# A change to a kernel

A Trainium2 kernel in raw Bass. Each change is traced through the code before it is run; then its result is given, and at the end why.

## The inputs

From the reference program:

~~~python
kernel_name = 'mk_conv_seq_d4_conv_nchw128_r2_268997'
~~~

The reference program's inputs, by name, type and shape:

~~~text
x: float32 [8, 64, 32, 32]
L0_conv_qkv_w: float32 [192, 64]
L0_conv_proj_w: float32 [64, 64]
L0_conv_attn_gn_g: float32 [64]
L0_conv_attn_gn_b: float32 [64]
L0_conv_he_dw_w: float32 [192, 1, 3, 3]
L0_conv_he_gn1_g: float32 [192]
L0_conv_he_gn1_b: float32 [192]
L0_conv_he_pw_w: float32 [192, 192]
L0_conv_he_gn2_g: float32 [192]
L0_conv_he_gn2_b: float32 [192]
L0_conv_alpha: float32 [1]
L0_conv_ffn_w1: float32 [128, 64]
L0_conv_ffn_gn1_g: float32 [128]
L0_conv_ffn_gn1_b: float32 [128]
L0_conv_ffn_w2: float32 [64, 128]
L0_conv_ffn_gn2_g: float32 [64]
L0_conv_ffn_gn2_b: float32 [64]
L1_conv_conv1_w: float32 [64, 64, 3, 3]
L1_conv_add1_w: float32 [64, 64, 3, 3]
L1_conv_bn1_g: float32 [64]
L1_conv_bn1_b: float32 [64]
L1_conv_conv2_w: float32 [64, 64, 3, 3]
L1_conv_add2_w: float32 [64, 64, 3, 3]
L1_conv_bn2_g: float32 [64]
L1_conv_bn2_b: float32 [64]
L2_conv_w1: float32 [64, 64, 3, 3]
L2_conv_w2: float32 [64, 64, 3, 3]
L2_conv_gamma1: float32 [64]
L2_conv_beta1: float32 [64]
L2_conv_mean1: float32 [64]
L2_conv_var1: float32 [64]
L2_conv_gamma2: float32 [64]
L2_conv_beta2: float32 [64]
L2_conv_mean2: float32 [64]
L2_conv_var2: float32 [64]
L3_conv_rb_w1: float32 [64, 64, 3, 3]
L3_conv_rb_b1: float32 [64]
L3_conv_rb_bn1: float32 [4, 64]
L3_conv_rb_w2: float32 [64, 64, 3, 3]
L3_conv_rb_b2: float32 [64]
L3_conv_rb_bn2: float32 [4, 64]
L3_conv_off_w: float32 [54, 64, 3, 3]
L3_conv_off_b: float32 [54]
L3_conv_dc_w: float32 [64, 64, 3, 3]
L3_conv_dc_b: float32 [64]
L3_conv_bn1: float32 [4, 64]
L3_conv_cv2_w: float32 [64, 64, 1, 1]
L3_conv_bn2: float32 [4, 64]
~~~

## The kernel

This version passes the check below. Parts that the changes do not touch are left out, as marked.

~~~python
from contextlib import ExitStack
import numpy as np
import concourse.bass as bass
from concourse import mybir
F32 = mybir.dt.float32
BF16 = mybir.dt.bfloat16
I32 = mybir.dt.int32
ALU = mybir.AluOpType
ACT = mybir.ActivationFunctionType
AX = mybir.AxisListType
ds = bass.ds
B, CH, H, W = 8, 64, 32, 32
HALVES = 2
NB = B // HALVES
PX = H * W
HP, WP = H + 2, W + 2
TAPS = 9
BANK = 512
NBANK = NB * PX // BANK
HW2 = H // 2
NTOK = HW2 * HW2
HEADS, HD = 8, 8
TOPK = NTOK // 2
ROUNDS = 3
AIM = TOPK - 4 * ROUNDS
STEP = 0.0085
TAKEN = -1.0e30
MAGIC = 12582912.0
LEVELS = 15.0
DG = 2
CG = CH // DG
TP = H + 2
NENT = TP * TP
TILES = PX // 128
STEPS = TILES * HALVES
GK = DG * TAPS
CHUNK = 2
SLOTS = 3
NJ, NI = 4, 16
CHAIN = [(0, 1)] * 4
COST_DVE, COST_CHAIN, COST_ACT = 1.2, 2.66, 1.9
# ... lines 42 to 66 left out
def constants():
# ... lines 68 to 81 left out
    one = [((slot[None] == NI * half[:, None] + i) * -2.0) for i in range(NI)]
    c["slots"] = np.tile(np.arange(8 * ROUNDS), 4)[None].repeat(128, 0)
# ... lines 84 to 104 left out
SMALL = ["ident", "mean8", "mean4", "sum8", "mean_pair", "half_nat", "half_perm", "head", "slots", "adder_out",
         "adder_x", "to_nat"]
GRIDS = ["grid_y", "grid_x", "grid_base"]
def halves(ap):
    return ap.rearrange("(c one) -> c one", one=1)
class Stats:
    def __init__(self, sem, sb, name, m, ps):
        self.m, self.ps, self.n = m, ps, 0
        self.to_pe, self.from_pe = sem(name + "_to_pe"), sem(name + "_from_pe")
        self.to_act, self.from_act = sem(name + "_to_act"), sem(name + "_from_act")
        self.mv = sb(name + "_mv", [128, m, 2])
        self.mean, self.dev, self.var = (sb(name + x, [128, m]) for x in ("_mean", "_dev", "_var"))
        self.scale, self.bias = sb(name + "_scale", [128, m]), sb(name + "_bias", [128, m])
        self.eps = None
# ... lines 119 to 142 left out
    def pe(self, t, m, matrix, n=0):
        t.wait_ge(self.to_pe, 2 * n + 1)
        t.matmul(self.ps[:, 0:m], matrix, self.mv[:, 0:m, 0], start=True, stop=True).then_inc(self.from_pe, 1)
        t.wait_ge(self.to_pe, 2 * n + 2)
        t.matmul(self.ps[:, 64:64 + m], matrix, self.var[:, 0:m], start=True, stop=True).then_inc(self.from_pe, 1)
    def act(self, a, m, n=0):
        a.wait_ge(self.to_act, n + 1)
        a.activation(self.var[:, 0:m], self.dev[:, 0:m], ACT.Sqrt).then_inc(self.from_act, 1)
def program(nc, A, C, out):
    tables = [nc.dram_tensor(f"neighbours{b}", [HALVES * DG * NENT, 4 * CG], F32).ap() for b in range(NB)]
    outer = ExitStack()
    with outer:
        def osb(n, s, d=F32):
            return outer.enter_context(nc.sbuf_tensor(n, s, d))
        K = {n: osb("c_" + n, [128, C[n].shape[1]]) for n in SMALL}
        X = osb("X", [128, NB * PX])
        XP = osb("XP", [128, NB, HP, WP])
        PS = outer.enter_context(nc.psum_tensor("PS", [128, NBANK, BANK], F32))
        P2 = osb("P2", [128, NB, HP, WP])
        RAW2 = osb("RAW2", [64, 2, 128, TAPS])
        BNV = osb("BNV", [128, 4])
# ... lines 164 to 172 left out
        def px_bank(t, k):
            return t[:, k // 2, 16 * (k % 2):16 * (k % 2) + 16, :]
        def patch(t, k, tap):
            y = 16 * (k % 2) + tap // 3
            return t[:, k // 2, y:y + 16, tap % 3:tap % 3 + W]
        def bank(k):
            return PS[:, k, :]
        def bank2(k):
            return PS[:, k, :].rearrange("p (y x) -> p y x", x=W)
        def phase(fn, recycle=False):
            with ExitStack() as st:
                def sb(n, s, d=F32):
                    return st.enter_context(nc.sbuf_tensor(f"{fn.__name__}_{n}", s, d))
                def sem(n):
                    if recycle:
                        recycled.append(nc.alloc_semaphore(name=f"{fn.__name__}_{n}"))
                        return recycled[-1]
                    return st.enter_context(nc.semaphore(f"{fn.__name__}_{n}"))
# ... lines 191 to 197 left out
        LL = lay0.enter_context(nc.sbuf_tensor("LL", [128, NB * NTOK], F32))
        HI = lay0.enter_context(nc.sbuf_tensor("HI", [128, 3, NB, HW2 + 2, HW2 + 2], F32))
        W0 = lay0.enter_context(nc.sbuf_tensor("W0", [128, 17, 128], F32))
        V0 = lay0.enter_context(nc.sbuf_tensor("V0", [128, 24], F32))
# ... lines 202 to 206 left out
        DW = lay0.enter_context(nc.sbuf_tensor("DW", [128, 3, NB, HW2, HW2], F32))
        HE = lay0.enter_context(nc.sbuf_tensor("HE", [128, 3, TAPS], F32))
        def v0(name, rep):
            o, n = vec[name]
            return V0[:, o:o + n].unsqueeze(2).broadcast_to([128, n, rep])
        V12t = lay0.enter_context(nc.sbuf_tensor("V12", [128, 4, 3, NB], F32))
        V12 = {n: V12t[:, i, :, :].rearrange("p s b -> p (s b)") for i, n in enumerate(("g", "b", "g2", "b2"))}
        VFt = lay0.enter_context(nc.sbuf_tensor("VF", [128, 2, 2, NB], F32))
        VF = {n: VFt[:, i, :, :].rearrange("p s b -> p (s b)") for i, n in enumerate("gb")}
        atn = ExitStack()
        outer.enter_context(atn)
        def asb(n, shape, d=F32):
            return atn.enter_context(nc.sbuf_tensor(n, shape, d))
        GROUPS = NB * HEADS
        qk_all = asb("qk", [128, 2, (NB + 1) * NTOK])
        VT = asb("VT", [128, NB * HALVES, HEADS, 2, HD + 1])
        VTf = VT[:, :, :, :, :].rearrange("p a b c d -> p (a b c d)")
        SUMS = asb("SUMS", [128, GROUPS, 2, 2, HD + 1])
        START = asb("START", [128, 4 * GROUPS])
        SLOPE = asb("SLOPE", [128, 4 * GROUPS])
        NEXT = asb("NEXT", [128, 4 * GROUPS])
        COUNT = asb("COUNT", [128, 4 * GROUPS])
        REDO = asb("REDO", [128, 1], I32)
        def attention(st, sb, sem):
# ... lines 231 to 246 left out
            KT = sb("KT", [128, NB, 2, 128])
            COV = sb("COV", [128, NB, 128])
            QCQ = sb("QCQ", [128, NB * NTOK])
            ksum = sb("ksum", [128, NB])
            KM = sb("KM", [128, NB, HALVES * HEADS])
# ... lines 252 to 257 left out
                    def load(dst, src, done=loads):
                        sp.dma_start(dst, src).then_inc(done, 16)
                        (nload if done is loads else nvec)[0] += 16
# ... lines 261 to 282 left out
                    def load(dst, src):
                        a.dma_start(dst, src).then_inc(raws, 16)
                        nraw[0] += 16
# ... lines 286 to 303 left out
                def _(g):
                    g.memset(HI[:, :, :, :, :], 0.0)
                    g.memset(XP[:, :, :, :], 0.0)
                    g.memset(BIAS3[:, :], 0.0)
                    g.memset(VT[:, :, :, :, :], 1.0)
                    g.drain().then_inc(ll_done, 1)
# ... lines 310 to 438 left out
                    def by_group(t, b):
                        return t[:, 32 * b:32 * b + 32].rearrange("p (h n) -> p h n", n=2)
                    def by_tile(k, b):
                        return PS[:, k, 32 * b:32 * b + 32].rearrange("p (n h) -> p h n", n=2)
# ... lines 443 to 468 left out
        def attend(st, sb, sem, exact):
# ... lines 470 to 474 left out
            S = sb("S", [128, 4, NTOK])
            WK = sb("WK", [128, 4, NTOK])
            E = sb("E", [128, 4, NTOK])
            EW = sb("EW", [128, 4, NTOK])
            minus = sb("minus", [128, 128])
            PT = sb("PT", [128, 4, NTOK])
            IND = sb("IND", [128, 4, NTOK])
# ... lines 482 to 495 left out
            SUMSf = SUMS[:, :, :, :, :].rearrange("p g a n d -> p (g a n d)")
            def flat(t):
                return t[:, :, :].rearrange("p u n -> p (u n)")
            with nc.Block() as blk:
                if exact:
                    @blk.sync
                    def _(sp):
                        sp.drain()
                    @blk.gpsimd
                    def _(g):
                        g.drain()
# ... lines 507 to 525 left out
                        def load(dst, src):
                            sp.dma_start(dst, src).then_inc(ahead, 16)
                            n[0] += 16
# ... lines 529 to 561 left out
                def _(a):
                    def queries(g):
                        for par in range(2):
                            b, hh = (g >> 3), (g & 7)
                            a.activation(stage[:, par, :, :], qk_all[:, 0, ds(b * NTOK, NTOK)]
                                         .rearrange("p (t n) -> p t n", t=2), ACT.Copy,
                                         scale=K["head"][:, ds(hh * 2 + par, 1)])
                        a.drain().then_inc(staged, 1)
                    def take_scores(g):
                        a.wait_ge(s_ps, g + 1)
                        a.activation(flat(S), PS[:, 0:2, :].rearrange("p a f -> p (a f)"), ACT.Copy,
                                     scale=float(HD) ** -0.5)
                        if not exact:
                            a.activation(neg[:, :], START[:, ds(g * 4, 4)], ACT.Copy, scale=-1.0)
                            a.drain()
                            for u in range(4):
                                a.activation(signs[:, u, :], S[:, u, :], ACT.Sign, bias=neg[:, u:u + 1],
                                             accum_out=above[:, u:u + 1])
                        a.drain().then_inc(s_sb, 1)
                    def exponentials(g):
                        a.activation(flat(E), flat(S), ACT.Exp)
                        a.drain()
                    def finish(g, left):
# ... lines 585 to 587 left out
                        a.wait_ge(pt_ps, g + 1)
                        a.activation(flat(PT), PS[:, 2:4, :].rearrange("p a f -> p (a f)"), ACT.Copy).then_inc(pt_sb, 1)
                        if left >= 1:
                            exponentials(g + 1)
# ... lines 592 to 613 left out
                    def scores(g):
                        t.wait_ge(staged, g + 1)
                        for par in range(2):
                            for nt in range(2):
                                mm = t.matmul(PS[:, par, NTOK * nt:NTOK * nt + NTOK], stage[:, par, nt, :],
                                              qk_all[:, 1, ds((g >> 3) * NTOK, NTOK)], start=True, stop=True)
                        mm.then_inc(s_ps, 1)
                    def turn(g):
                        t.wait_ge(e_done, g + 2)
                        for u in range(4):
                            for mt in range(2):
                                c = 256 * (u % 2) + 128 * mt
                                tok = slice(128 * mt, 128 * mt + 128)
                                t.matmul(PS[:, 2 + u // 2, c:c + 128], E[:, u, tok], K["ident"][:, :],
                                         start=True, stop=False)
                                mm = t.matmul(PS[:, 2 + u // 2, c:c + 128], EW[:, u, tok], minus[:, :],
                                              start=False, stop=True)
                        mm.then_inc(pt_ps, 1)
                    def values(g):
                        t.wait_ge(pt_sb, g + 1)
                        for par in range(2):
                            for nt in range(2):
                                u = 2 * par + nt
                                for mt in range(2):
                                    mm = t.matmul(PS[:, 4, D1 * u:D1 * u + D1], PT[:, u, 128 * mt:128 * mt + 128],
                                                  VTf[:, ds(g * 4 * D1 + (2 * par + mt) * D1, D1)],
                                                  start=(mt == 0), stop=(mt == 1))
                        mm.then_inc(o_ps, 1)
# ... lines 642 to 705 left out
                    def select(g):
                        v.wait_ge(s_sb, g + 1)
                        v.memset(mark[:, 0:1], 0.0)
                        if exact:
                            v.wait_ge(e_done, g + 1)
                            v.memset(mark[:, 1:2], 0.0)
                            take_all(g)
                        else:
                            take_above(g)
                        v.sem_inc(p_done, 1)
                    v.tensor_scalar(minus[:, :], K["ident"][:, :], -1.0, None, ALU.mult)
# ... lines 717 to 732 left out
        def top_k(st, sb, sem):
            attend(st, sb, sem, exact=False)
        phase(top_k)
        def top_k_exact(st, sb, sem):
            attend(st, sb, sem, exact=True)
# ... lines 738 to 741 left out
        def high_bands(st, sb, sem):
            at_ps, at_sb, pr_ps, o_done = (sem(n) for n in ("at_ps", "at_sb", "pr_ps", "o_done"))
            AO = sb("AO", [128, NB * NTOK])
            Y = sb("Y", [128, NB, NTOK])
            O = sb("O", [128, 2, GROUPS, 2, HD])
# ... lines 747 to 756 left out
            def stats(v, t):
                for m in range(12):
                    v.bn_stats(st6[:, m, :], t[:, m // NB, m % NB, :])
                v.drain()
                for m in range(12):
                    v.bn_aggr(gn.mv[:, m, :], st6[:, m, :])
# ... lines 763 to 829 left out
                def _(a):
                    a.wait_ge(at_ps, 1)
                    a.activation(AO[:, :], PS[:, 0:2, :].rearrange("p a f -> p (a f)"), ACT.Copy).then_inc(at_sb, 1)
                    gn.act(a, 12)
                    a.wait_ge(silu_in, 1)
                    for m in range(12):
                        a.activation(act[:, m // NB, m % NB, :], dwf[:, m // NB, m % NB, :], ACT.Silu,
                                     scale=gn.scale[:, m:m + 1], bias=gn.bias[:, m:m + 1])
                    a.drain().then_inc(silu_done, 1)
                    gnp.act(a, NB)
                    gn.act(a, 12, n=1)
# ... lines 841 to 942 left out
        def l1(n, s):
            return lay1.enter_context(nc.sbuf_tensor(n, s, F32))
        WC = [l1(f"WC{i}", [128, TAPS, 128]) for i in range(2)]
        AW = [l1(f"AW{i}", [128, TAPS, CH]) for i in range(2)]
        AN = [l1(f"AN{i}", [128, TAPS, CH]) for i in range(2)]
        WSUM = [l1(f"WSUM{i}", [128, 128]) for i in range(2)]
        def block_weights(v, dst, ps9, masks, cols=CH):
            for h in range(HALVES):
                v.tensor_scalar(dst[:, :, 64 * h:64 * h + cols], ps9, K[masks][:, h:h + 1], None, ALU.mult)
# ... lines 952 to 957 left out
                def _(sp):
                    sp.dma_start(sign[:, :], C["adder_sign"]).then_inc(loads, 16)
                    sp.wait_ge(loads, 16)
                @blk.gpsimd
                def _(g):
                    g.wait_ge(w_ps, 4)
                    g.memset(P2[:, :, :, :], 0.0)
                    g.drain()
                @blk.tensor
                def _(t):
                    for q in range(4):
                        for tap in range(TAPS):
                            mm = t.matmul(PS[:, 2 * q + tap // 8, 64 * (tap % 8):64 * (tap % 8) + 64],
                                          RAW1[:, q, :, tap], K["ident"][0:64, 0:64], start=True, stop=True)
                        mm.then_inc(w_ps, 1)
# ... lines 973 to 996 left out
        class Quantiser:
            def __init__(self, sem, spare):
                self.big, self.rcp = spare[0:64, 0, 0:2], spare[:, 0, 4:6]
                self.row = spare[0:1, 1, 0:128].rearrange("p (a b) -> p a b", a=2)
                self.top, self.one = spare[0:1, 1, 128:130], spare[0:1, 2, 0:128]
                self.tanh, self.one_set, self.m_sb, self.m_ps, self.q_sb, self.w_ps = (
                    sem("q_" + n) for n in ("tanh", "one_set", "m_sb", "m_ps", "q_sb", "w_ps"))
            def act(self, a):
                for i in range(2):
                    a.activation(RAW2[:, i, :, :], RAW2[:, i, :, :], ACT.Tanh)
                a.drain().then_inc(self.tanh, 1)
            def gpsimd(self, g):
                g.memset(self.one, 1.0)
                g.drain().then_inc(self.one_set, 1)
            def dve(self, v):
                v.wait_ge(self.tanh, 1)
                for i in range(2):
                    v.tensor_reduce(self.big[:, i:i + 1], RAW2[:, i, :, :], AX.XY, ALU.max,
                                    apply_absolute_value=True)
                v.drain().then_inc(self.m_sb, 1)
                v.wait_ge(self.m_ps, 1)
                v.tensor_copy(self.row.rearrange("p a b -> p (a b)"), PS[0:1, NBANK - 1, 0:128])
                v.drain()
                v.tensor_reduce(self.top, self.row, AX.X, ALU.max)
                v.drain().then_inc(self.m_sb, 1)
                v.wait_ge(self.m_ps, 2)
# ... lines 1023 to 1026 left out
                for f, g, p, q in ((None, 0.5, ALU.mult, ALU.add), (LEVELS, MAGIC, ALU.mult, ALU.add),
                                   (MAGIC, 2.0, ALU.subtract, ALU.mult), (LEVELS, None, ALU.subtract, None)):
                    for i in range(2):
                        t = RAW2[:, i, :, :]
                        s = self.rcp[0:64, i:i + 1] if f is None else f
                        if g is None:
                            v.tensor_scalar(t, t, s, None, p)
                        else:
                            v.tensor_scalar(t, t, s, g, p, q)
                    v.drain()
                v.drain().then_inc(self.q_sb, 1)
            def pe_before(self, t, k):
                if k == 2:
                    t.wait_ge(self.m_sb, 1)
                    for i in range(2):
                        mm = t.matmul(PS[0:1, NBANK - 1, 64 * i:64 * i + 64], self.big[:, i:i + 1],
                                      K["ident"][0:64, 0:64], start=True, stop=True)
                    mm.then_inc(self.m_ps, 1)
                elif k == 4:
# ... lines 1046 to 1051 left out
            def pe_turn(self, t):
                for i in range(2):
                    for tap in range(TAPS):
                        mm = t.matmul(PS[:, 4 + 2 * i + tap // 8, 64 * (tap % 8):64 * (tap % 8) + 64],
                                      RAW2[:, i, :, tap], K["ident"][0:64, 0:64], start=True, stop=True)
                mm.then_inc(self.w_ps, 1)
            def dve_weights(self, v):
                v.wait_ge(self.w_ps, 1)
                for i, w in enumerate((W1, W2)):
                    block_weights(v, w, PS[:, 4 + 2 * i:6 + 2 * i, :].rearrange("p a (t o) -> p (a t) o", o=CH)
                                  [:, 0:TAPS, :], "half_nat")
                v.drain()
        def adder_layer(layer, src):
            def run(st, sb, sem):
                CP = sb("CP", [128, NB, HP, WP])
                Z = sb("Z", [128, SLOTS, NJ, CHUNK * PX])
                BOX = P2[:, :, 1:H + 1, 1:W + 1]
                SO_all = XP[:, :, :, :].rearrange("p b y x -> p (b y x)")
                rowsum = SO_all[:, 0:NB * HP * W].rearrange("p (b y x) -> p b y x", b=NB, x=W)
                SO = SO_all[:, 0:NB * PX]
# ... lines 1072 to 1074 left out
                ready, c_ps, c_sb, box = sem("ready"), sem("c_ps"), sem("c_sb"), sem("box")
                quantiser = None if layer else Quantiser(sem, Z[:, SLOTS - 1, 0:3, :])
                z_dve, z_act = sem("z_dve"), sem("z_act")
                z_free = [sem(f"z_free{i}") for i in range(SLOTS)]
                s_ps, s_sb, normed, nat_ps, border = (sem(n) for n in ("s_ps", "s_sb", "normed", "nat_ps", "border"))
                CBANK = CHUNK * PX // BANK
# ... lines 1081 to 1085 left out
                def made(ch, ty, r, engine):
                    return ty * mine[engine][-1] + (ch * 3 * mine[engine][-1] + mine[engine][r])
                def use(ch, ty, r):
                    n = len(rows[r % SLOTS::SLOTS])
                    return ty * n + (ch * 3 * n + r // SLOTS + 1)
                def seen(ch, ty, tx):
                    return CP[:, CHUNK * ch:CHUNK * ch + CHUNK, ds(ty, H), tx:tx + W]
                def z(r, j):
                    return Z[:, r % SLOTS, j, :].rearrange("p (b y x) -> p b y x", b=CHUNK, y=H)
                def weight(ty, tx, j, i):
                    return ds(ty * 3 * CH + (tx * CH + NI * j + i), 1)
                with nc.Block() as blk:
# ... lines 1098 to 1119 left out
                    def _(t):
                        for slot in range(SLOTS):
                            t.sem_inc(z_free[slot], 1)
                        for k in range(NBANK):
                            if quantiser:
# ... lines 1125 to 1133 left out
                        for ch in range(NB // CHUNK):
                            banks = range(CBANK * ch, CBANK * ch + CBANK)
                            t.wait_ge(c_sb, CBANK * ch + CBANK)
                            for k in banks:
                                t.matmul(bank(k), WSUM[layer][:, :], ones[:, :].broadcast_to([128, BANK]),
                                         start=True, stop=False, skip_group_check=True)
                            with t.Fori(0, 3, 1) as ty:
# ... lines 1141 to 1163 left out
                    def _(a):
# ... lines 1165 to 1172 left out
                        for ch in range(NB // CHUNK):
                            with a.Fori(0, 3, 1) as ty:
                                for r, row in enumerate(rows):
                                    maps = [(j, i, taps[0]) for j, (i, taps, e) in enumerate(row) if e == "act"]
                                    if not maps:
                                        continue
# ... lines 1179 to 1187 left out
                        if not layer:
                            a.wait_ge(normed, 1)
                            for b in range(NB):
                                a.activation(P2[:, b, 1:H + 1, 1:W + 1],
                                             SO[:, PX * b:PX * b + PX].rearrange("p (y x) -> p y x", y=H), ACT.Relu,
                                             scale=gn.scale[:, 0:1], bias=gn.bias[:, 0:1])
                            a.drain()
                    @blk.vector
                    def _(v):
# ... lines 1197 to 1201 left out
                        for ch in range(NB // CHUNK):
                            with v.Fori(0, 3, 1) as ty:
                                for r, row in enumerate(rows):
                                    maps = [(j, i, taps) for j, (i, taps, e) in enumerate(row) if e == "dve"]
                                    if not maps:
                                        continue
                                    v.wait_ge(z_free[r % SLOTS], use(ch, ty, r))
                                    for j, i, taps in maps:
                                        op = v.tensor_scalar(z(r, j), seen(ch, ty, taps[0]),
                                                             AWf[:, weight(ty, taps[0], j, i)], 0.0,
                                                             ALU.subtract, ALU.max)
                                    for j, i, taps in maps:
                                        for tx in taps[1:]:
                                            v.drain()
                                            for b in range(CHUNK):
# ... lines 1217 to 1249 left out
        def l3(n, s, d=F32):
            return lay3.enter_context(nc.sbuf_tensor(n, s, d))
        INV2, SHIFT2 = l3("INV2", [128, 2]), l3("SHIFT2", [128, 2])
        WB = [l3(f"WB{i}", [128, TAPS, 128]) for i in range(3)]
        INV, SHIFT = l3("INV", [128, 4]), l3("SHIFT", [128, 4])
        DC = l3("DC", [128, 5, CH])
        CV2 = l3("CV2", [128, 1, 128])
        AP = l3("AP", [128, NB, HP, WP], BF16)
        T1 = P2
        NG = STEPS * GK
        GR = l3("GR", [128, 3, NG])
        def sampler(st, sb, sem):
            STAGES = 7
            AT_STEP = {0: 0, 1: 1, 3: 2, 4: 3, 6: 4, 7: 5, 8: 6}
            RING = 4
            ws = ("rb_w1", "rb_w2", "off_w")
            G = [sb(f"G{i}", [128, GK, 4 * CG]) for i in range(RING)]
            VAL = sb("VAL", [128, 2, GK, CG])
            VT = sb("VT", [128, 2, 5, 128])
            Y = sb("Y", [128, 2, BANK])
            U = sb("U", [128, 2, BANK])
            T = sb("T", [128, PX])
            H2, OFF = sb("H2", [128, PX]), sb("OFF", [128, PX])
            HT, OT = sb("HT", [128, TILES, 128]), sb("OT", [128, TILES, 128])
            pos, low, above = sb("pos", [128, 2, NG]), sb("low", [128, 2, NG]), sb("above", [128, 2, NG])
            whole = sb("whole", [128, 2, NG], I32)
            mask = sb("mask", [128, STEPS, GK])
            IDX = sb("IDX", [128, 2, STEPS, GK], I32)
            W4 = sb("W4", [128, 2, STEPS, GK, 4])
            raw = [G[i][0:64, :, :].rearrange("p k f -> p (k f)")[:, 0:128 * TAPS].rearrange("p (c t) -> p c t", t=TAPS)
                   for i in range(3)]
            rest = G[3][0:64, :, :].rearrange("p k f -> p (k f)")
            rawdc = rest[:, 0:CH * TAPS].rearrange("p (c t) -> p c t", t=TAPS)
            dcs = rest[:, CH * TAPS:2 * CH * TAPS].rearrange("p (k c) -> p k c", c=CG)
            rawcv = rest[:, 2 * CH * TAPS:2 * CH * TAPS + 128]
            root2, root3 = sb("root2", [128, 2]), sb("root3", [128, 4])
            loads, gridded, cleared, root, rooted, split, w_ps, w_sb, scaled = (
                sem(n) for n in ("loads", "gridded", "cleared", "root", "rooted", "split", "w_ps", "w_sb", "scaled"))
            NLOAD = 16 * (1 + HALVES * (len(ws) + 1))
            quant_ps, quant_sb, acts, layer2_ps, layer2 = (
                sem(n) for n in ("quant_ps", "quant_sb", "acts", "layer2_ps", "layer2"))
            block1_ps, block1, block2_ps, block2 = (sem(n) for n in ("block1_ps", "block1", "block2_ps", "block2"))
            off_ps, off_sb, off_t_ps, off_t, h_t_ps, h_t, masked, indexed = (
                sem(n) for n in ("off_ps", "off_sb", "off_t_ps", "off_t", "h_t_ps", "h_t", "masked", "indexed"))
            stored = [sem(f"stored{b}") for b in range(NB)]
            arrived = [sem(f"arrived{i}") for i in range(RING)]
            used, val, t_ps, t_sb, d_ps, d_sb, leaky, e_ps, e_sb, final, written = (
                sem(n) for n in ("used", "val", "t_ps", "t_sb", "d_ps", "d_sb", "leaky", "e_ps", "e_sb", "final",
                                 "written"))
            off3 = OT[:, :, :].rearrange("p t (h c) -> p (t h) c", h=HALVES)
            PRE = PS[:, 6:8, :]
            PREf = PRE.rearrange("p k f -> p (k f)")
            PREimg = PRE.rearrange("p k (y x) -> p (k y) x", x=W)
            NSTORE = 4 * 4 * HALVES * DG
            per_bank = 4 * HALVES
            def image(b):
                return slice(PX * b, PX * b + PX)
            def inner(t, b):
                return t[:, b, 1:H + 1, 1:W + 1]
            def square(t):
                return t.rearrange("p (y x) -> p y x", x=W)
            def convolve(t, w, src, b):
                for k in range(2):
                    for tap in range(TAPS):
                        mm = t.matmul(PS[:, 6 + k, :], w[:, tap, :], patch(src, 2 * b + k, tap), start=(tap == 0),
                                      stop=(tap == TAPS - 1))
                return mm
            def turn(t, src):
                for tl in range(TILES):
                    mm = t.transpose(PS[:, 6 + tl // 4, 128 * (tl % 4):128 * (tl % 4) + 128],
                                     src[:, 128 * tl:128 * tl + 128], K["ident"][:, :])
                return mm
            def stage_pe(t, b, s):
# ... lines 1323 to 1337 left out
                elif s == 4:
                    t.wait_ge(block2, b + 1)
                    turn(t, H2).then_inc(h_t_ps, 1)
                elif s == 5:
                    t.wait_ge(h_t, b + 1)
                    convolve(t, WB[2], XP, b).then_inc(off_ps, 1)
                else:
                    t.wait_ge(off_sb, b + 1)
                    turn(t, OFF).then_inc(off_t_ps, 1)
            def stage_act(a, b, s):
                if s == 0:
# ... lines 1349 to 1360 left out
                elif s == 5:
                    a.wait_ge(off_ps, b + 1)
                    a.activation(OFF[:, :], PREf, ACT.Identity, bias=BIAS3[:, 4:5]).then_inc(off_sb, 1)
                elif s == 6:
                    a.wait_ge(off_t_ps, b + 1)
                    a.activation(OT[:, :, :].rearrange("p t c -> p (t c)"), PREf, ACT.Copy)
                    a.drain().then_inc(off_t, 1)
                    a.activation(mask[:, :, :], off3[:, :, 2 * GK:3 * GK], ACT.Sigmoid).then_inc(masked, 1)
            def stage_dve(v, b, s):
                if s == 0:
                    v.wait_ge(quant_sb, b + 1)
                    v.tensor_scalar(T[:, :], T[:, :], 0.0, 1.0, ALU.max, ALU.min)
                    v.drain()
                    v.tensor_scalar(T[:, :], T[:, :], LEVELS, MAGIC, ALU.mult, ALU.add)
# ... lines 1375 to 1377 left out
                elif s == 1:
# ... lines 1379 to 1383 left out
                    v.drain()
                    v.tensor_scalar(T[:, :], T[:, :], 1.0, LEVELS, ALU.min, ALU.mult)
                    v.drain()
                    v.tensor_scalar(T[:, :], T[:, :], MAGIC, MAGIC, ALU.add, ALU.subtract)
# ... lines 1388 to 1391 left out
                elif s == 3:
                    v.wait_ge(block2_ps, b + 1)
                    v.scalar_tensor_tensor(out=H2[:, :], in0=PREf, scalar=INV[:, 1:2], in1=X[:, image(b)],
                                           op0=ALU.mult, op1=ALU.add)
                    v.drain()
                    v.tensor_scalar(H2[:, :], H2[:, :], SHIFT[:, 1:2], 0.0, ALU.add, ALU.max)
                    v.drain()
                    v.tensor_copy(inner(XP, b), square(H2[:, :]))
                    v.drain().then_inc(block2, 1)
                elif s == 6:
                    v.wait_ge(off_t, b + 1)
                    v.wait_ge(gridded, 48)
                    p3 = pos[:, :, :].rearrange("p a (t k) -> p a t k", k=GK)
                    for axis in range(2):
                        v.tensor_tensor(p3[:, axis], off3[:, :, axis:2 * GK:2],
                                        GR[:, axis, :].rearrange("p (t k) -> p t k", k=GK), ALU.add)
                    v.drain()
                    v.tensor_scalar(pos[:, :, :], pos[:, :, :], -1.0, float(H), ALU.max, ALU.min)
                    v.drain()
                    v.tensor_copy(whole[:, :, :], pos[:, :, :])
# ... lines 1412 to 1429 left out
                    mk = mask[:, :, :].rearrange("p t k -> p (t k)")
                    w4 = W4[:, b % 2].rearrange("p t k c -> p (t k) c")
                    v.tensor_tensor(above[:, 0, :], above[:, 0, :], mk, ALU.mult)
                    v.tensor_tensor(pos[:, 0, :], pos[:, 0, :], mk, ALU.mult)
                    v.drain()
                    for c, (wy, wx) in enumerate(((above, above), (above, pos), (pos, above), (pos, pos))):
                        v.tensor_tensor(w4[:, :, c], wy[:, 0, :], wx[:, 1, :], ALU.mult)
                    v.drain()
            def weights_pe(t):
                t.wait_ge(loads, NLOAD)
                t.wait_ge(split, 1)
                for i in range(3):
                    m = A["L3_conv_" + ws[i]].shape[0]
                    for tap in range(TAPS):
                        t.matmul(PS[:, 2 * i + tap // 8, 64 * (tap % 8):64 * (tap % 8) + m],
                                 raw[i][0:m, :, tap], K["ident"][0:m, 0:m], start=True, stop=True)
                t.matmul(PS[:, 1, 64:128], rawcv, K["ident"][0:64, 0:64], start=True, stop=True)
                for c in range(5):
                    n = min(4, GK - 4 * c) * CG
                    mm = t.matmul(PS[0:n, 1, 128 + 64 * c:192 + 64 * c],
                                  dcs.rearrange("o g c -> o (g c)")[:, 128 * c:128 * c + n],
                                  K["ident"][0:64, 0:64], start=True, stop=True)
                mm.then_inc(w_ps, 1)
            def weights_dve(v):
                v.wait_ge(w_ps, 1)
                v.wait_ge(cleared, 1)
                for i in range(3):
                    m = A["L3_conv_" + ws[i]].shape[0]
                    block_weights(v, WB[i], PS[:, 2 * i:2 * i + 2, :].rearrange("p a (t o) -> p (a t) o", o=CH)
                                  [:, 0:TAPS, 0:m], "half_nat", m)
                block_weights(v, CV2, PS[:, 1:2, 64:128], "half_nat")
                v.tensor_copy(DC[:, 0:4, :], PS[:, 1, 128:384].rearrange("p (a o) -> p a o", o=CH))
                v.tensor_copy(DC[0:64, 4, :], PS[0:64, 1, 384:448])
                v.drain().then_inc(w_sb, 1)
            def steps(engine, stage, weights, sample):
                for s in range(STAGES):
                    stage(engine, 0, s)
                    if s == 0 and weights:
                        weights(engine)
                for th in range(NB * STEPS):
                    sample(th)
                    b, step = th // STEPS, th % STEPS
                    if b + 1 < NB and step in AT_STEP:
                        stage(engine, b + 1, AT_STEP[step])
            with nc.Block() as blk:
                @blk.gpsimd
                def _(g):
                    g.memset(AP[:, :, :, :], 0.0)
                    g.memset(WB[2][:, :, :], 0.0)
                    g.drain().then_inc(cleared, 1)
                    for th in range(NB * STEPS):
                        b, step = th // STEPS, th % STEPS
                        if step == 0:
                            g.wait_ge(indexed, b + 1)
                            g.wait_ge(stored[b], 16 * NSTORE)
                        if th >= RING:
                            g.wait_ge(used, th - RING + 1)
                        for k in range(GK):
                            g.indirect_dma_start(G[th % RING][:, k, :], None, tables[b],
                                                 bass.IndirectOffsetOnAxis(ap=IDX[:, b % 2, step, k:k + 1], axis=0))\
                             .then_inc(arrived[th % RING], 16)
                @blk.sync
                def _(sp):
                    def load(dst, src):
                        sp.dma_start(dst, src).then_inc(loads, 16)
                    load(rawdc, A["L3_conv_dc_w"].rearrange("o c ky kx -> o c (ky kx)"))
                    for h in range(HALVES):
                        for i, n in enumerate(ws):
                            load(raw[i][0:A["L3_conv_" + n].shape[0], 64 * h:64 * h + 64, :],
                                 A["L3_conv_" + n].rearrange("o c ky kx -> o c (ky kx)"))
                        load(rawcv[:, 64 * h:64 * h + 64], A["L3_conv_cv2_w"].rearrange("o c ky kx -> o (c ky kx)"))
                    for i, g in enumerate(GRIDS):
                        sp.dma_start(GR[:, i, :], C[g]).then_inc(gridded, 16)
                    sp.wait_ge(loads, NLOAD)
                    def write(b):
                        for h in range(HALVES):
                            sp.dma_start(out[NB * h + b].rearrange("c y x -> c (y x)"),
                                         X[64 * h:64 * h + 64, image(b)]).then_inc(written, 16)
                    for b in range(NB):
                        table = tables[b].rearrange("(q ey ex) (k c) -> q ey ex k c", q=HALVES * DG, ey=TP, k=4)
                        sp.wait_ge(h_t, b + 1)
                        for yr in range(4):
                            for dy in range(2):
                                for dx in range(2):
                                    first = yr - dy + 1
                                    for q in range(HALVES * DG):
                                        sp.dma_start(
                                            table[q, first:first + 29:4, 1 - dx:1 - dx + W, 2 * dy + dx, :]
                                            .rearrange("e x c -> x e c"),
                                            HT[32 * yr:32 * yr + 32, :, CG * q:CG * q + CG])\
                                          .then_inc(stored[b], 16)
                        if b:
                            sp.wait_ge(final, 2 * b)
                            write(b - 1)
                    sp.wait_ge(final, 2 * NB)
                    write(NB - 1)
                    sp.wait_ge(written, 16 * HALVES * NB)
                    for b in range(NB):
                        sp.wait_ge(stored[b], 16 * NSTORE)
                @blk.vector
                def _(v):
                    def sample(th):
                        gt, w4 = G[th % RING], W4[:, (th // STEPS) % 2, th % STEPS]
                        v.wait_ge(arrived[th % RING], 16 * GK * (th // RING + 1))
                        g3 = gt[:, :, :].rearrange("p k (q c) -> p (k q) c", q=4)
                        v.tensor_tensor(g3, g3, w4.rearrange("p k q -> p (k q)").unsqueeze(2)
                                        .broadcast_to([128, GK * 4, CG]), ALU.mult)
                        v.drain()
                        if th >= 2:
                            v.wait_ge(t_ps, th - 1)
                        v.tensor_reduce(VAL[:, th % 2, :, :], gt[:, :, :].rearrange("p k (q c) -> p k c q", q=4),
                                        AX.X, ALU.add)
                        v.drain().then_inc(val, 1)
                        v.sem_inc(used, 1)
                        if th % per_bank == per_bank - 1:
                            k = th // per_bank
                            y, u, x = Y[:, k % 2, :], U[:, k % 2, :], X[:, BANK * k:BANK * k + BANK]
                            v.wait_ge(d_sb, k + 1)
                            v.scalar_tensor_tensor(out=y, in0=y, scalar=0.1, in1=y, op0=ALU.mult, op1=ALU.max)
                            v.drain().then_inc(leaky, 1)
                            v.wait_ge(e_sb, k + 1)
                            v.scalar_tensor_tensor(out=u, in0=u, scalar=0.1, in1=u, op0=ALU.mult, op1=ALU.max)
                            v.drain()
                            v.tensor_tensor(x, x, u, ALU.add)
                            v.drain().then_inc(final, 1)
                    v.tensor_scalar(INV2[:, :], BV2[:, 3, :], 1e-5, None, ALU.add)
                    v.tensor_scalar(INV[:, :], BV3[:, 3, :], 1e-5, None, ALU.add)
                    v.drain().then_inc(root, 1)
                    v.wait_ge(rooted, 1)
# ... lines 1559 to 1572 left out
                    v.drain().then_inc(scaled, 1)
                    v.wait_ge(loads, NLOAD)
                    for d in range(DG):
                        v.tensor_copy(dcs[:, TAPS * d:TAPS * d + TAPS, :],
                                      rawdc[:, CG * d:CG * d + CG, :].rearrange("o c k -> o k c"))
                    v.drain().then_inc(split, 1)
                    v.wait_ge(cleared, 1)
                    steps(v, stage_dve, weights_dve, sample)
                @blk.tensor
                def _(t):
                    def sample(th):
                        tl, h, k = th // 2, th % 2, th // per_bank
                        t.wait_ge(val, th + 1)
                        if th >= 2:
                            t.wait_ge(t_sb, th - 1)
                        flat = VAL[:, th % 2, :, :].rearrange("p k c -> p (k c)")
                        for c in range(5):
                            n = min(128, GK * CG - 128 * c)
                            o = 128 * c if c < 4 else 128 * (th % 2)
                            mm = t.transpose(PS[0:n, th % 2 if c < 4 else 2, o:o + 128],
                                             flat[:, 128 * c:128 * c + n], K["ident"][:, :])
                        mm.then_inc(t_ps, 1)
                        t.wait_ge(t_sb, th + 1)
                        if th % per_bank == 0 and k >= 2:
                            t.wait_ge(d_sb, k - 1)
                        for c in range(5):
                            n = min(128, GK * CG - 128 * c)
                            mm = t.matmul(PS[64 * h:64 * h + 64, 3 + k % 2, 128 * (tl % 4):128 * (tl % 4) + 128],
                                          DC[0:n, c, :], VT[0:n, th % 2, c, :], start=(c == 0), stop=(c == 4))
                        if th % per_bank == per_bank - 1:
                            mm.then_inc(d_ps, 1)
                            t.wait_ge(leaky, k + 1)
                            t.matmul(bank(5), CV2[:, 0, :], Y[:, k % 2, :], start=True, stop=True).then_inc(e_ps, 1)
                    steps(t, stage_pe, weights_pe, sample)
                @blk.scalar
                def _(a):
                    def sample(th):
                        k = th // per_bank
                        a.wait_ge(t_ps, th + 1)
                        a.activation(VT[:, th % 2, 0:4, :], PS[:, th % 2, :].rearrange("p (a c) -> p a c", c=128),
                                     ACT.Copy)
                        a.activation(VT[0:64, th % 2, 4, :], PS[0:64, 2, 128 * (th % 2):128 * (th % 2) + 128], ACT.Copy)
                        a.drain().then_inc(t_sb, 1)
                        if th % per_bank == per_bank - 1:
                            a.wait_ge(d_ps, k + 1)
                            a.activation(Y[:, k % 2, :], bank(3 + k % 2), ACT.Identity, scale=INV[:, 2:3],
                                         bias=SHIFT[:, 2:3]).then_inc(d_sb, 1)
                            a.wait_ge(e_ps, k + 1)
                            a.activation(U[:, k % 2, :], bank(5), ACT.Identity, scale=INV[:, 3:4],
                                         bias=SHIFT[:, 3:4]).then_inc(e_sb, 1)
                    a.wait_ge(root, 1)
                    a.activation(root2[:, :], INV2[:, :], ACT.Sqrt)
# ... lines 1625 to 1630 left out
def kernel(**inputs):
# ... lines 1632 to 1637 left out
    for name, value in inputs.items():
        a = _np.ascontiguousarray(value)
        arrays["in_" + name] = a
        args[name] = nc.dram_tensor("in_" + name, a.shape, _mybir.dt.from_np(a.dtype), kind="ExternalInput").ap()
    for name, a in constants().items():
        arrays["const_" + name] = a
        consts[name] = nc.dram_tensor("const_" + name, a.shape, _mybir.dt.from_np(a.dtype), kind="ExternalInput").ap()
    out = nc.dram_tensor("out", (B, CH, H, W), F32, kind="ExternalOutput").ap()
# ... lines 1646 to 1649 left out
~~~

## The check

Each version is built for the chip and then run in the instruction-level simulator with its race detector on. The run must end, and the outputs must be finite and agree with the reference within bounds. A version can fail by a data race, a semaphore race, a deadlock, NaN or inf, wrong values, a read of memory that it has not written, or a refusal by the build. The simulator fills memory that was never written with NaN and refuses most reads of bytes that still belong to an earlier tile.

## Change 1, to the kernel above

~~~diff
--- before.py
+++ after.py
@@ -1264,7 +1264,6 @@
             RING = 4
             ws = ("rb_w1", "rb_w2", "off_w")
             G = [sb(f"G{i}", [128, GK, 4 * CG]) for i in range(RING)]
-            VAL = sb("VAL", [128, 2, GK, CG])
             VT = sb("VT", [128, 2, 5, 128])
             Y = sb("Y", [128, 2, BANK])
             U = sb("U", [128, 2, BANK])
@@ -1293,8 +1292,8 @@
                 sem(n) for n in ("off_ps", "off_sb", "off_t_ps", "off_t", "h_t_ps", "h_t", "masked", "indexed"))
             stored = [sem(f"stored{b}") for b in range(NB)]
             arrived = [sem(f"arrived{i}") for i in range(RING)]
-            used, val, t_ps, t_sb, d_ps, d_sb, leaky, e_ps, e_sb, final, written = (
-                sem(n) for n in ("used", "val", "t_ps", "t_sb", "d_ps", "d_sb", "leaky", "e_ps", "e_sb", "final",
+            val, t_ps, t_sb, d_ps, d_sb, leaky, e_ps, e_sb, final, written = (
+                sem(n) for n in ("val", "t_ps", "t_sb", "d_ps", "d_sb", "leaky", "e_ps", "e_sb", "final",
                                  "written"))
             off3 = OT[:, :, :].rearrange("p t (h c) -> p (t h) c", h=HALVES)
             PRE = PS[:, 6:8, :]
@@ -1483,7 +1482,7 @@
                             g.wait_ge(indexed, b + 1)
                             g.wait_ge(stored[b], 16 * NSTORE)
                         if th >= RING:
-                            g.wait_ge(used, th - RING + 1)
+                            g.wait_ge(t_ps, th - RING + 1)
                         for k in range(GK):
                             g.indirect_dma_start(G[th % RING][:, k, :], None, tables[b],
                                                  bass.IndirectOffsetOnAxis(ap=IDX[:, b % 2, step, k:k + 1], axis=0))\
@@ -1534,13 +1533,7 @@
                         g3 = gt[:, :, :].rearrange("p k (q c) -> p (k q) c", q=4)
                         v.tensor_tensor(g3, g3, w4.rearrange("p k q -> p (k q)").unsqueeze(2)
                                         .broadcast_to([128, GK * 4, CG]), ALU.mult)
-                        v.drain()
-                        if th >= 2:
-                            v.wait_ge(t_ps, th - 1)
-                        v.tensor_reduce(VAL[:, th % 2, :, :], gt[:, :, :].rearrange("p k (q c) -> p k c q", q=4),
-                                        AX.X, ALU.add)
                         v.drain().then_inc(val, 1)
-                        v.sem_inc(used, 1)
                         if th % per_bank == per_bank - 1:
                             k = th // per_bank
                             y, u, x = Y[:, k % 2, :], U[:, k % 2, :], X[:, BANK * k:BANK * k + BANK]
@@ -1585,12 +1578,14 @@
                         t.wait_ge(val, th + 1)
                         if th >= 2:
                             t.wait_ge(t_sb, th - 1)
-                        flat = VAL[:, th % 2, :, :].rearrange("p k c -> p (k c)")
                         for c in range(5):
+                            taps = slice(4 * c, min(GK, 4 * c + 4))
                             n = min(128, GK * CG - 128 * c)
                             o = 128 * c if c < 4 else 128 * (th % 2)
-                            mm = t.transpose(PS[0:n, th % 2 if c < 4 else 2, o:o + 128],
-                                             flat[:, 128 * c:128 * c + n], K["ident"][:, :])
+                            for q in range(4):
+                                mm = t.matmul(PS[0:n, th % 2 if c < 4 else 2, o:o + 128],
+                                              G[th % RING][:, taps, CG * q:CG * q + CG], K["ident"][:, :],
+                                              start=(q == 0), stop=(q == 3))
                         mm.then_inc(t_ps, 1)
                         t.wait_ge(t_sb, th + 1)
                         if th % per_bank == 0 and k >= 2:
~~~

### Trace

1. The diff, hunk by hunk.
 - Hunk 1 drops SBUF tensor `VAL` [128, 2, 18, 32], which frees 4608 bytes per partition.
 - Hunk 2 drops semaphore `used`; the name tuple and the string tuple each lose one entry.
 - Hunk 3 changes the Pool gate on ring slot `G[th % RING]` from `used` to `t_ps`, with the same value `th - RING + 1`.
 - Hunk 4 has DVE keep only the in-place multiply on `G`, then `v.drain().then_inc(val, 1)`. The wait on `t_ps`, the `tensor_reduce` and `v.sem_inc(used, 1)` go.
 - Hunk 5 replaces PE's five transposes of `VAL` with 5 x 4 accumulating matmuls. `G[th % RING][:, taps, CG*q:CG*q+CG]` is stationary and `ident` is moving, into banks `th % 2` and 2.

2. Hunk 2, names. The left side lists val, t_ps, t_sb, d_ps, d_sb, leaky, e_ps, e_sb, final, written, which is ten. The strings list the same ten in the same order. Printed uses of `used` and `VAL` were the Pool wait, the DVE increment, the reduce and `flat`, and all are gone. Stage bodies are partly left out, but `VAL` held only sampled values.

3. Hunk 5, shapes. CG = 32 and GK = 18. For c=0, taps 0:4 give 4 x 32 = 128 columns and n = min(128, 576) = 128. For c=3, taps 12:16 and n=128. For c=4, taps = slice(16, min(18, 20)) gives 2 x 32 = 64 columns, and n = 576 - 512 = 64. The output is `PS[0:n, ..., o:o+128]`, with 128 columns from `ident`. Contraction is over 128 partitions on both sides. All agree.

4. Does the product equal the old transpose? A matmul gives lhsT.T @ rhs, so out[m, j] = sum over p of G[p, m] * I[p, j] = G[j, m]. With m = 32*(k - 4c) + channel, row m of chunk c was `VAL` column 128c + m in "(k c)" order, so the order is the same. The last axis of `G` is "(q c)", because the old reduce used `"p k (q c) -> p k c q"`. Hence `CG*q:CG*q+CG` picks corner q, and the sum over q is the old reduction. Each q is used once.

5. Is the stationary operand legal? It is fp32 in SBUF, partitions 0-127 through dim 0, then steps 128 x 4 and 1 x 32. Both later dims stay inside the row of 18*128 elements: the last read is tap 17, column 127. The Trainium skill (SBUF) says an operand is a start address plus step/count pairs in a 4-D layout with partitions from dim 0 alone, which this satisfies. No other printed stationary operand has two free dims that cannot merge, while `patch` is such a moving operand. A builder objection remains a small residual risk, not a printed fact.

6. PSUM accumulation. For th=0: c=0 opens at bank 0 columns 0:128 with q=0 `start=True`, adds q=1,2 and stops at q=3; then c=1 opens at columns 128:256 of the same bank. Does the second start harm the first group? The Trainium skill (PSUM) says `first_mm` clears bits over the bank x quadrants but not data. Group c=0 is finished by then, so its data stand. No two groups are open together. c=4 goes to bank 2, rows 0:64, columns 0:128 for even th and 128:256 for odd, again a lone group. The final matmuls use banks 3, 4 and 5.

7. PSUM against ACT. At th=2 PE writes bank 0 after `t.wait_ge(t_sb, th - 1)`, a wait for 1. It has already passed `t.wait_ge(t_sb, th + 1)` of th=1, which is 2, so ACT's reads of bank 1 and bank 2 for th=1 are over. There is no same-bank meeting, although PE now occupies the banks longer. ACT reads only after `t_ps >= th + 1`, carried by `mm`, the q=3 matmul of c=4. The skill (TensorE) states that matmuls complete in program order, so all twenty are finished. At th=0 the earlier weight reads of banks 0-5 by DVE precede its first `val`, on which PE waits.

8. Who writes `G` before PE reads it? DVE waits `arrived[th % RING] >= 16*18*(th//4 + 1)`, so at th=0 it needs 288, all eighteen gathers. Then comes the in-place multiply, then `v.drain().then_inc(val, 1)`. PE waits `val >= th + 1`. Every byte read is covered by gathers k = 0..17, 128 floats each, and all partitions.

9. When may Pool overwrite slot 0? At th=4 it waits `t_ps >= 1`. That count comes with the last matmul reading `G[0]`, and those reads came after `val >= 1`, hence after the DVE multiply. Middle trip th=30: `t_ps >= 27` means sample 26 is read, and 26 % 4 = 2 = 30 % 4. Last, th=63: `t_ps >= 60`, sample 59, slot 3. `t_ps` rises once per sample, from PE alone, so no foreign increment meets this wait.

10. Can `arrived` counts mix rounds? Round-two gathers of slot 0 start after `t_ps >= 1`, which follows `val`, which follows DVE's wait for 288. So round-two increments come after the round-one wait, as needed.

11. What did the removed DVE wait on `t_ps` order besides `VAL`? DVE can now run up to the ring's depth ahead of PE. `Y[:, k % 2]` is guarded by `v.wait_ge(d_sb, k + 1)`. ACT rewriting `U[:, k % 2]` needs `e_ps >= k + 1`, hence `leaky >= k + 1`, which DVE raises after finishing step k-1. `W4` is written and read by DVE only. `IDX[:, (b + 1) % 2]`, rewritten in stage 6 at step 8 of image b, was last read by gathers of image b-1, whose arrivals DVE has waited for. `H2` is rewritten after `block2_ps >= b + 1`, behind PE's earlier turn in PE order. `off3` and `mask` of the next image reach ACT only through DVE's later `block2`. None leaned on the lost wait.

12. The first gathers overwrite `raw` and `dcs`, which live in `G`. Pool waits `indexed >= 1`, and DVE's `weights_dve` waits `w_ps` after stage 0, before stage 6. The line raising `indexed` is left out and untouched.

13. Deadlock? Of PE's samples, gather th needs th-4 only. PE's stage after sample n waits on DVE or ACT stages placed at steps up to n, and DVE reaches step n on gathers that need PE only at n-4. At th=7 DVE waits `d_sb >= 1`: PE needs `val >= 8`, already raised, then gives `d_ps`; ACT gives `d_sb`. `leaky` and `e_ps` follow. There is no cycle.

14. NaN or accuracy? `ident` zeros times finite `G` give zero. Any NaN gathered would already have spoiled the old multiply and reduce. fp32 sums in PSUM change only rounding. The positions that feed rounding into indices were computed earlier from `OFF`, so no discrete choice for sampling moves.

15. Weighing. No fault was met. The riskiest new access is Pool's refill of `G[th % RING]` while PE reads it, closed by `g.wait_ge(t_ps, th - RING + 1)` with the increment on the last matmul. The remaining doubt is the builder's view of a two-dim stationary operand. The forecast is a pass.

Verdict before the run: it passes the check (chance of passing: 88 in 100).

### Result

The version was refused by the build.

~~~text
AssertionError: matmul: the stationary operand (lhsT) lowers to [[2304, 128], [128, 4], [1, 32]], which must be a [K, M] pattern with exactly one free dimension (got 3 dims including the partition dim); slice or rearrange lhsT so its free dims merge (the compiler back end: "RHS AP can only have one free dimension")
  line 1574, in sampler: @blk.tensor
  line 1601, in _: steps(t, stage_pe, weights_pe, sample)
  line 1469, in steps: sample(th)
  line 1586, in sample: mm = t.matmul(PS[0:n, th % 2 if c < 4 else 2, o:o + 128],
~~~

## Trying a fix

The message rejects the stationary operand of the new `t.matmul` in PE's `sample`. Its pattern is [[2304, 128], [128, 4], [1, 32]]: 2304 = GK * 4 * CG per partition, four taps 128 floats apart, and 32 channels. `G[th % RING][:, taps, CG * q:CG * q + CG]` takes one corner of each tap, so a tap's run of 32 never reaches the next at 128 and the dims cannot merge. Step 5 judged this legal by the 4-D layout and left only a residual doubt. A repair needs one free dim per stationary operand and the same PSUM rows. One tap and corner gives [1, 32], and tap i of a chunk belongs in rows 32i to 32i + 31. Regrouping `G` by corner would instead alter every gather's destination. No other printed stationary operand has this slip.

~~~diff
--- before.py
+++ after.py
@@ -1580,11 +1580,10 @@
                             t.wait_ge(t_sb, th - 1)
                         for c in range(5):
-                            taps = slice(4 * c, min(GK, 4 * c + 4))
-                            n = min(128, GK * CG - 128 * c)
                             o = 128 * c if c < 4 else 128 * (th % 2)
-                            for q in range(4):
-                                mm = t.matmul(PS[0:n, th % 2 if c < 4 else 2, o:o + 128],
-                                              G[th % RING][:, taps, CG * q:CG * q + CG], K["ident"][:, :],
-                                              start=(q == 0), stop=(q == 3))
+                            for i in range(min(4, GK - 4 * c)):
+                                for q in range(4):
+                                    mm = t.matmul(PS[CG * i:CG * i + CG, th % 2 if c < 4 else 2, o:o + 128],
+                                                  G[th % RING][:, 4 * c + i, CG * q:CG * q + CG], K["ident"][:, :],
+                                                  start=(q == 0), stop=(q == 3))
                         mm.then_inc(t_ps, 1)
                         t.wait_ge(t_sb, th + 1)
~~~

Each stationary operand is now 128 partitions by 32 adjacent floats. The 18 taps fill rows 0:128 for four chunks and 0:64 for the fifth, exactly what ACT copies. Each group of four corners closes before the next opens, so no start flag harms an open sum. The last matmul still carries `t_ps`, so counts stay. The new risk is the builder's view of an output starting at partition 96, which the Trainium skill (TensorE) allows; a pass is likely. Chance of passing: 82 in 100.

The patched version passed the check.

The pass confirms that one tap and one corner per stationary operand satisfies the build, with outputs starting at partition 96 too. It also covers the gate on `t_ps` together with the patch, though no run tested that hunk alone; the patched version was not run on a chip. The patch cures the fault for the check and keeps all of the change. It gives up the wide operand: 72 matmuls per sample instead of 20.

## Why change 1 failed

The rule that decides the case is in the build's message, which quotes the compiler back end: matmul's stationary operand may have only one free dimension. The general operand layout is wider than what this operand may use. Before the change, `VAL` held the summed corners with taps and channels adjacent. `flat` merged them, so each chunk handed to PE was a single run.

On a chip. The build refuses this version, so no program exists and nothing reaches a chip.

The trace in hindsight. Step 5 went wrong. It wrote out the pattern correctly and then called it legal from the general operand layout, without a check for a narrower limit on the weight load. It even noted that no other printed stationary operand has two free dims that cannot merge, and that `patch` is a moving operand, then reduced this to a "small residual risk".

The clue was in print: `RAW2[:, i, :, tap]`, `raw[i][0:m, :, tap]` and `E[:, u, tok]` each keep one free dim, strided or not, and `dcs` is flattened before slicing, as `VAL` was through `flat`.

Step 15 repeated the doubt but ranked the refill of `G` as the riskiest access. The first run ended in the build and tested none of the ordering. The patched version keeps the waits and increments of the change and passed, which agrees with steps 9 and 13 on the refill and on deadlock.

To carry over. When a change feeds matmul's stationary operand (lhsT) from a new slice, write its step and count pairs and check that the free dims merge into one; several free dims in a moving operand such as `patch` do not show that lhsT may have them.
